# A change to a kernel

A Trainium2 kernel in raw Bass for eight cores. Each change is traced through the code before it is run; then its result is given, and at the end why.

## The inputs

From the reference program:

~~~python
kernel_name = 'mk_adj_preln_d1_adj_r2_3fd27f'
_drawn_inputs = setup_inputs
def setup_inputs(seed: int=0):
    np.random.seed(seed)
    _w = jnp.asarray
    def _rec_inputs():
        import jax
        import jax.numpy as jnp
        _gk = jax.random.key(seed)
        x = -9.29e-06 + 0.01 * jax.random.normal(jax.random.fold_in(_gk, 1), (8192, 128), jnp.float32)
        _a = jax.random.bernoulli(jax.random.fold_in(_gk, 2), 0.000976562, (8192, 8192))
        _af = _a.astype(jnp.float32)
        adj = _af
        return (x, adj)
    x, adj = _rec_inputs()
    def _L0_gnn_setup():
        import jax, jax.numpy as jnp
        import numpy as np
        N = 2048
        IN_C = 128
        OUT_C = 128
        H = 4
        D = OUT_C // H
        C_CURV = 1.0
        EPS = 1e-15
        MAX_TANH_ARG = 1.0 - 1e-05
        NEG_INF = -1e+30
        def logmap0(x, c):
            sqrt_c = jnp.sqrt(c)
            xn = jnp.maximum(jnp.linalg.norm(x, axis=-1, keepdims=True), EPS)
            arg = jnp.minimum(sqrt_c * xn, MAX_TANH_ARG)
            return jnp.arctanh(arg) * x / (sqrt_c * xn)
        def expmap0(v, c):
            sqrt_c = jnp.sqrt(c)
            vn = jnp.maximum(jnp.linalg.norm(v, axis=-1, keepdims=True), EPS)
            return jnp.tanh(sqrt_c * vn) * v / (sqrt_c * vn)
        key = jax.random.key(seed)
        k_x, k_adj, k_w, k_al, k_ar = jax.random.split(key, 5)
        x = 0.01 * jax.random.normal(k_x, (N, IN_C), dtype=jnp.float32)
        adj = (jax.random.uniform(k_adj, (N, N)) < 0.004).astype(jnp.float32)
        lim_w = float(np.sqrt(6.0 / (IN_C + OUT_C)))
        W = jax.random.uniform(k_w, (OUT_C, IN_C), minval=-lim_w, maxval=lim_w, dtype=jnp.float32)
        lim_a = float(np.sqrt(6.0 / (H + D)))
        a_l = jax.random.uniform(k_al, (H, D), minval=-lim_a, maxval=lim_a, dtype=jnp.float32)
        a_r = jax.random.uniform(k_ar, (H, D), minval=-lim_a, maxval=lim_a, dtype=jnp.float32)
        bias = jnp.zeros((OUT_C,), dtype=jnp.float32)
        return {'x': x, 'adj': adj, 'W': W, 'a_l': a_l, 'a_r': a_r, 'bias': bias}
    _L0_gnn_all = _L0_gnn_setup()
    _L0_gnn_in = {k: v for k, v in _L0_gnn_all.items() if k in ('W', 'a_l', 'a_r', 'bias')}
    del _L0_gnn_all
    return {'x': x, 'adj': adj, 'L0_gnn_W': _L0_gnn_in['W'], 'L0_gnn_a_l': _L0_gnn_in['a_l'], 'L0_gnn_a_r': _L0_gnn_in['a_r'], 'L0_gnn_bias': _L0_gnn_in['bias']}
def setup_inputs(seed=0):
    import zlib
    import numpy as np
    out = dict(_drawn_inputs(seed))
    spreads = {'L0_gnn_bias': (0.0, 0.1)}
    factors = {}
    for name, (base, spread) in spreads.items():
        noise = np.random.default_rng([zlib.crc32(name.encode()), seed]).standard_normal(out[name].shape)
        drawn = base * np.exp(spread * noise) if base else spread * noise
        out[name] = jnp.asarray(drawn.astype(out[name].dtype))
    for name, factor in factors.items():
        out[name] = (out[name] * factor).astype(out[name].dtype)
    return out
~~~

## The kernel

This version passes the check below. Parts that the changes do not touch are left out, as marked.

~~~python
from contextlib import ExitStack
import concourse.bass as bass
from concourse import mybir
P = 128
ALU = mybir.AluOpType
ACT = mybir.ActivationFunctionType
AX = mybir.AxisListType.X
F32 = mybir.dt.float32
BF16 = mybir.dt.bfloat16
I32 = mybir.dt.int32
U32 = mybir.dt.uint32
NCORES = 8
HEADS = 4
BITS = 8
SEG = 64
SLOTS = 24
NEAR = 12
# ... lines 18 to 20 left out
RING = 4
# ... lines 22 to 27 left out
class Steps:
    def __init__(self, eng, sem):
        self.eng, self.sem, self.n = eng, sem, 0
    def done(self, ins):
        self.n += 1
        ins.then_inc(self.sem, 1)
        return self.n
    def wait(self):
        self.eng.wait_ge(self.sem, self.n)
# ... lines 37 to 43 stand in the diff
    OWN = adj.shape[0] // P
    WORDS = N // BITS
    NCH = N // CHUNK
    BPC = CHUNK // WORDS
    CHUNKS = OWN * NCH
    NSEG = WORDS // SEG
    CANDS = NSEG * 8
# ... lines 51 to 60 stand in the diff
    OVER = SLOTS - NEAR
    FARW = OVER + HEADS + 1
# ... lines 63 to 80 stand in the diff
        def ps(name, shape, dt=F32):
            return ctx.enter_context(nc.psum_tensor(name, shape, dt))
        def sem(name):
            return ctx.enter_context(nc.semaphore(name))
        ident = sb("ident", [P, P])
# ... lines 86 to 90 left out
        headsel = sb("headsel", [P, HEADS])
        biasb = sb("biasb", [P, D])
        neg_tiny = sb("neg_tiny", [P, 1])
        ltri = sb("ltri", [P, P], BF16)
        allones = sb("allones", [P, P], BF16)
        iota_e = sb("iota_e", [P, P])
        zeros = sb("zeros", [P, OWN], BF16)
        ones = sb("ones", [P, 1])
        acol = sb("acol", [P, 2])
        ablk = sb("ablk", [P, 2 * HEADS])
# ... lines 101 to 121 stand in the diff
        spare = sb("spare", [P, CANDS])
# ... lines 123 to 135 left out
        far = sb("far", [P, OWN, FARW])
        more = sb("more", [P, OWN], BF16)
        moref = sb("moref", [P, OWN])
# ... lines 139 to 144 stand in the diff
        dest = sb("dest", [P, OWN])
# ... lines 146 to 150 left out
        vel = sb("vel", [P, HEADS])
        vlg = sb("vlg", [P, OVER + 1, HEADS])
        vprob = sb("vprob", [P, OVER + 1, HEADS])
# ... lines 154 to 164 left out
        flagrow = sb("flagrow", [1, OWN])
# ... lines 166 to 175 stand in the diff
        d_z, d_sig = GGflat[:, 4096:4096 + D], GGflat[:, 4224:4224 + D]
        d_row = GGflat[:, 4352:4357]
        keys = ps("keys", [P, 2, WORDS])
        po = ps("po", [P, 2, 512])
        pt = ps("pt", [P, 2, 512])
        x_landed = [sem(f"x_landed{i}") for i in range(NPIECE)]
        w_landed = sem("w_landed")
        const_landed = sem("const_landed")
        adj_landed = [sem(f"adj_landed{i}") for i in range(ADJ_RING)]
        tiny_set = sem("tiny_set")
        rows_finite = sem("rows_finite")
        w_turned = sem("w_turned")
        a_spread = sem("a_spread")
# ... lines 189 to 196 stand in the diff
        root_ready = sem("root_ready")
        arg_ready = sem("arg_ready")
        logs_ready = sem("logs_ready")
# ... lines 200 to 207 stand in the diff
        keys_read = sem("keys_read")
# ... lines 209 to 215 left out
        weighted = sem("weighted")
# ... lines 217 to 226 left out
        x_moved = sem("x_moved")
# ... lines 228 to 233 stand in the diff
        gated = sem("gated")
# ... lines 235 to 247 left out
        d_block = sem("d_block")
# ... lines 249 to 255 left out
        d_ask = [sem(f"d_ask{k}") for k in range(3)]
# ... lines 257 to 272 stand in the diff
            return eng.value_load(anyi[0:1, 0:1], min_val=0, max_val=OWN)
        def po_of(quad):
            return po if quad % 2 == 0 else keys[:, 1, :].rearrange("p (b n) -> p b n", b=2)
# ... lines 276 to 312 stand in the diff
            sp.wait_ge(out_stored, 16 * OVERFLOW)
            sp.wait_ge(scattered, 16)
            with sp.If(any_flagged(sp) > 0):
                for t in range(OWN):
                    sp.wait_ge(d_tile, 2 * t + 1)
                    sp.dma_start(d_pen, adj[t * P:(t + 1) * P, :]).then_inc(d_adj, 16)
                    sp.wait_ge(d_tile, 2 * t + 2)
                    sp.dma_start(out[t * P:(t + 1) * P, :], d_z).then_inc(d_stored, 16)
                    sp.wait_ge(d_stored, 16 * t + 16)
# ... lines 322 to 345 stand in the diff
                for k in range(index.shape[1]):
                    nc.gpsimd.indirect_dma_start(
                        buf[:, k, :], None, table, bass.IndirectOffsetOnAxis(ap=index[:, k:k + 1], axis=0),
                        bounds_check=N - 1, oob_is_err=False).then_inc(done, 16)
            for t in range(OWN):
                pool.wait_ge(lists_ready, t + 1)
                if t >= RING:
                    pool.wait_ge(summed, t - RING + 1)
# ... lines 354 to 356 left out
            pool.wait_ge(summed, OWN - RING + 1)
# ... lines 358 to 367 stand in the diff
                .then_inc(vpool_step, 1)
# ... lines 369 to 378 left out
        def _(act):
            def sign(n):
                act.wait_ge(adj_landed[n % ADJ_RING], 16 * (n // ADJ_RING + 1))
                if n >= SIGN_RING:
                    act.wait_ge(packed, n - SIGN_RING + 1)
                nc.scalar.activation(signs[:, n % SIGN_RING, :], adjbuf[:, n % ADJ_RING, :], ACT.Sign,
                                     bias=neg_tiny[:, :]).then_inc(signed, 1)
            def roots(part):
# ... lines 387 to 393 stand in the diff
                act.wait_ge(arg_ready, part + 1)
                nc.scalar.activation(sm[:, 3, t0:t1], sm[:, 1, t0:t1], ACT.Ln, bias=1.0, scale=1.0) \
# ... lines 396 to 424 stand in the diff
                for h in range(HEADS):
                    here = slice(h * HD, (h + 1) * HD)
                    last = nc.scalar.activation(ends[:, t, here], po[:, t % 2, here], ACT.Copy,
                                                scale=rden[:, t, h:h + 1])
                last.then_inc(sums_kept, 1)
# ... lines 430 to 436 stand in the diff
                    keep_sums(t - LAG - 2)
# ... lines 438 to 440 left out
            def gates(group):
                t0, t1 = GROUPS[group]
                act.wait_ge(o_ready, group + 1)
                nc.scalar.activation(gate[:, t0:t1, :], o[:, t0:t1, :], ACT.Sigmoid).then_inc(gate_ready, 1)
# ... lines 445 to 476 left out
            with act.If(any_flagged(act) > 0):
                with act.Fori(0, OWN):
# ... lines 479 to 482 left out
                    for k, (dst, src, func) in enumerate(((d_sig, d_z, ACT.Sigmoid),
# ... lines 484 to 486 left out
                        act.sem_clear(d_ask[k])
# ... lines 488 to 499 stand in the diff
                    if t >= 2:
                        pe.wait_ge(keys_read, t - 1)
                    for half in range(WORDS // 512):
                        nc.tensor.matmul(keys[:, t % 2, half * 512:(half + 1) * 512], onesrow[:, :],
                                         posrow[:, half * 512:(half + 1) * 512], start=True, stop=False)
                pe.wait_ge(signed, n + 1)
                for k in range(BPC):
                    for half in range(WORDS // 512):
                        at = k * WORDS + half * 512
                        last = nc.tensor.matmul(keys[:, t % 2, half * 512:(half + 1) * 512],
                                                packw[:, c * BPC + k, :], signs[:, n % SIGN_RING, at:at + 512],
# ... lines 511 to 543 stand in the diff
                    pe.wait_ge(sums_kept, t - 1)
                pe.wait_ge(weighted, t + 1)
# ... lines 546 to 557 left out
            def move(dst, src):
# ... lines 559 to 565 stand in the diff
# ... lines 566 to 569 left out
            move(pt[:, 1, V_FAR:V_FAR + FARW], lambda j: far[:, j, :]).then_inc(lists_moved, 1)
# ... lines 571 to 579 left out
            with pe.If(any_flagged(pe) > 0):
                with pe.Fori(0, OWN):
                    with pe.Fori(0, T):
# ... lines 583 to 594 left out
                        last.then_inc(d_turned, 1)
# ... lines 596 to 600 left out
                        last.then_inc(d_sums, 1)
        @block.vector
        def _(dve):
            V = nc.vector
# ... lines 605 to 618 stand in the diff
                    st.done(V.bn_stats(bn[:, t, :], X[:, t, :]))
# ... lines 620 to 639 stand in the diff
                sd, rn = root[:, 0, t0:t1], root[:, 1, t0:t1]
                n, arg, lm, lp, a2, poly, tmp, sumsq = (sm[:, k, t0:t1] for k in range(8))
                if stage == 0:
                    st.done(V.tensor_tensor(tmp, s[1], s[4], ALU.subtract))
                    st.step(V.tensor_tensor(sumsq, s[2], s[5], ALU.add))
                    st.step(V.scalar_tensor_tensor(tmp, tmp, D / 4, tmp, ALU.mult, ALU.mult))
                    st.step(V.tensor_tensor(sumsq, sumsq, tmp, ALU.add))
                    V.tensor_scalar(var[:, t0:t1], sumsq, 1.0 / D, EPS_LN, ALU.mult, ALU.add).then_inc(var_ready, 1)
                elif stage == 1:
                    dve.wait_ge(root_ready, 2 * part + 2)
                    st.step(V.reciprocal(sd, sd))
                    st.step(V.tensor_tensor(n, rn, sd, ALU.mult))
                    st.step(V.tensor_scalar(n, n, EPS_NORM, None, ALU.max))
                    V.tensor_scalar(arg, n, MAX_TANH_ARG, None, ALU.min).then_inc(arg_ready, 1)
                    st.step(V.reciprocal(n, n))
                    st.done(V.tensor_tensor(n, n, sd, ALU.mult))
                    dve.wait_ge(arg_ready, part + 1)
                    st.step(V.tensor_tensor(a2, arg, arg, ALU.mult))
                    st.step(V.tensor_scalar(poly, a2, 1.0 / 9, 1.0 / 7, ALU.mult, ALU.add))
                    st.step(V.tensor_tensor(poly, poly, a2, ALU.mult))
                    for c in (1.0 / 5, 1.0 / 3):
                        st.step(V.scalar_tensor_tensor(poly, poly, c, a2, ALU.add, ALU.mult))
                    st.step(V.scalar_tensor_tensor(poly, poly, 1.0, arg, ALU.add, ALU.mult))
                else:
                    dve.wait_ge(logs_ready, 2 * part + 2)
                    st.step(V.tensor_tensor(lp, lp, lm, ALU.subtract))
# ... lines 666 to 676 stand in the diff
                for s in range(NSEG):
                    last = V.max(cand[:, t, 8 * s:8 * s + 8], keys[:, t % 2, s * SEG:(s + 1) * SEG])
                last.then_inc(keys_read, 1)
# ... lines 680 to 711 left out
            def weigh_logits(t):
                L = lg[:, t % 2, :, :]
                near = L[:, 0:NEAR, :]
# ... lines 715 to 721 stand in the diff
                largest = ends[:, t:t + 1, D:D + HEADS]
                att.step(V.tensor_reduce(ends[:, t, D:D + HEADS], L.rearrange("p k h -> p h k"), AX, ALU.max))
                V.tensor_tensor(L, L, largest.broadcast_to([P, NEAR + 1, HEADS]), ALU.subtract) \
                    .then_inc(logits_ready, 1)
            def weigh_rows(t):
                b = t % 2
                den = ends[:, t, D + HEADS:FW]
# ... lines 729 to 741 stand in the diff
                step(V.tensor_reduce(dst, G[:, t % RING, 0:slots, 0:D].rearrange("p k c -> p c k"), AX, ALU.add))
                step(V.tensor_tensor(dst, dst, one_more, ALU.add))
# ... lines 744 to 746 left out
                return V.tensor_tensor(by_head(dst), by_head(dst), along(rden[:, t, :], HD), ALU.mult)
# ... lines 748 to 757 stand in the diff
                    summed_at = st.n
# ... lines 759 to 787 stand in the diff
                extract(t)
# ... lines 789 to 874 left out
            vfar = vlg[:, 0:OVER, :]
            near_max, near_den = pt[:, 0, D:D + HEADS], pt[:, 0, D + HEADS:FW]
# ... lines 877 to 883 stand in the diff
            step(V.tensor_reduce(vmax[:, :], vlg[:, :, :].rearrange("p k h -> p h k"), AX, ALU.max))
            V.tensor_tensor(vlg[:, :, :], vlg[:, :, :], vmax[:, :].unsqueeze(1).broadcast_to([P, OVER + 1, HEADS]),
# ... lines 886 to 897 stand in the diff
# ... lines 898 to 908 left out
            with dve.If(any_flagged(dve) > 0):
# ... lines 910 to 914 left out
                def alone(ins):
                    ins.then_inc(d_step, 1)
                    dve.wait_ge(d_step, 1)
                    dve.sem_clear(d_step)
# ... lines 919 to 922 left out
                with dve.Fori(0, OWN) as t:
# ... lines 924 to 942 stand in the diff
                        alone(V.tensor_tensor(rescale_log, oldmax, newmax, ALU.subtract))
                        alone(V.tensor_copy(oldmax, newmax))
                        V.tensor_tensor(L, L, along(newmax, P), ALU.subtract).then_inc(d_logits, 1)
# ... lines 946 to 972 left out
def kernel(x, adj, L0_gnn_W, L0_gnn_a_l, L0_gnn_a_r, L0_gnn_bias):
# ... lines 974 to 977 left out
    N = 8192
    MINE = N // NCORES
    OWN = MINE // P
    W = N // BITS
# ... lines 982 to 984 left out
    consts = {
        "ident": np.eye(P, dtype=np.float32),
        "packw": packw.astype(ml_dtypes.bfloat16),
# ... lines 988 to 993 stand in the diff
        "iota_e": np.ascontiguousarray(np.broadcast_to(np.arange(P, dtype=np.float32), (P, P))),
    }
    x, adj = np.asarray(x), np.asarray(adj)
    shared = {"W": L0_gnn_W, "a_l": L0_gnn_a_l, "a_r": L0_gnn_a_r, "bias": L0_gnn_bias, **consts}
    shared = {f"in_{name}": np.ascontiguousarray(a) for name, a in shared.items()}
    feeds = []
# ... lines 1000 to 1007 stand in the diff
    args.append(nc.dram_tensor("out", (MINE, P), F32, kind="ExternalOutput").ap())
# ... lines 1009 to 1011 left out
~~~

## The check

Each version is built for the chip and then run in the instruction-level simulator with its race detector on. The run must end, and the outputs must be finite and agree with the reference within bounds. A version can fail by a data race, a semaphore race, a deadlock, NaN or inf, wrong values, a read of memory that it has not written, or a refusal by the build. The simulator fills memory that was never written with NaN and refuses most reads of bytes that still belong to an earlier tile.

## Change 1, to the kernel above

~~~diff
--- before.py
+++ after.py
@@ -37,7 +37,7 @@
     def step(self, ins):
         self.done(ins)
         self.wait()
-def build(nc, x, adj, W, a_l, a_r, bias, ident_d, packw_d, posrow_d, onesrow_d, selfid_d, headsel_d, ltri_d,
+def build(nc, x, adj, W, a_l, a_r, bias, ident_d, packw_d, posrow_d, onesrow_d, selfid_d, selfent_d, headsel_d, ltri_d,
           allones_d, iota_e_d, out):
     N, D = x.shape
     T = N // P
@@ -51,10 +51,11 @@
     HD = D // HEADS
     ROW = D + HEADS
     RW = ROW + HEADS
+    HW = ROW + 1
     QUADS = T // 4
     PIECE = 8
     NPIECE = T // PIECE
-    C_RING, SQ_RING = 4, 2
+    RT_RING, SQ_RING = 8, 2
     EXPO = 127 * WORDS
     ENTRIES = PEEL * SLOTS
     NEAR_ROUNDS = -(-NEAR // 8)
@@ -63,18 +64,15 @@
     PAD = 4.0 * EXPO
     FW = D + 2 * HEADS
     LAST = OWN - 1
-    PARTS = ((0, 32), (32, 64))
+    PARTS = ((0, 48), (48, 64))
     GROUPS = ((0, OWN // 2), (OWN // 2, OWN), (OWN, OWN + 1))
     EARLY, LATE, OVERFLOW = range(len(GROUPS))
-    SIGN_AFTER_QUAD = (5, 6, 7, 8, 9, 10, 11, 12)
-    ROOTS_AFTER_QUAD, LOGS_AFTER_QUAD = (7, 13), 9
-    STORES_AFTER_CHUNK = (17, 18)
-    POOL_PIECES = 5
+    ROOTS_AFTER_QUAD, LOGS_AFTER_QUAD = 13, 15
     V_POOL = 4
     V_FAR, V_X = 16, 256
     LAG = 3
     SUMS_AT, KEEP_AT, PROBS_AT = 1, NCH // 2, NCH - 2
-    table = nc.dram_tensor("table", (N, ROW), F32, kind="Internal").ap()
+    table = nc.dram_tensor("table", (N, HW), F32, kind="Internal").ap()
     with ExitStack() as ctx:
         def sb(name, shape, dt=F32):
             return ctx.enter_context(nc.sbuf_tensor(name, shape, dt))
@@ -101,21 +99,21 @@
         wraw = sb("wraw", [P, D])
         waug = sb("waug", [P, RW])
         X = sb("X", [P, T, D])
-        rT_own = sb("rT_own", [P, OWN, P])
-        H = sb("H", [P, T, RW])
+        r_own = sb("r_own", [P, OWN, D])
+        H = sb("H", [P, T, HW])
+        own_el = sb("own_el", [P, OWN, HEADS])
         bn = sb("bn", [P, T, 6])
-        mean = sb("mean", [P, T])
+        nmean = sb("nmean", [P, T])
         var = sb("var", [P, T])
         norm2 = sb("norm2", [P, T])
         root = sb("root", [P, 2, T])
         sm = sb("sm", [P, 8, T])
-        factor = sb("factor", [P, T])
-        GG = sb("GG", [P, RING * NEAR, ROW])
+        GG = sb("GG", [P, RING * NEAR, HW])
         G = GG[:, :, :].rearrange("p (b k) r -> p b k r", b=RING)
         GGflat = GG[:, :, :].rearrange("p k r -> p (k r)")
-        SPAN = PIECE * D
-        centred = GGflat[:, 0:C_RING * SPAN].rearrange("p (b t c) -> p b t c", b=C_RING, c=D)
-        squares = GGflat[:, C_RING * SPAN:(C_RING + SQ_RING) * SPAN].rearrange("p (b t c) -> p b t c", b=SQ_RING, c=D)
+        rTs = GGflat[:, 0:RT_RING * 4 * P].rearrange("p (b n) -> p b n", b=RT_RING)
+        squares = GGflat[:, RT_RING * 4 * P:RT_RING * 4 * P + SQ_RING * PIECE * D] \
+            .rearrange("p (b t c) -> p b t c", b=SQ_RING, c=D)
         adjbuf = sb("adjbuf", [P, ADJ_RING, CHUNK])
         signs = sb("signs", [P, SIGN_RING, CHUNK], BF16)
         cand = sb("cand", [P, OWN + 1, CANDS])
@@ -139,6 +137,8 @@
         selfl = sb("selfl", [P, OWN, HEADS])
         lg = sb("lg", [P, 2, NEAR + 1, HEADS])
         prob = sb("prob", [P, 2, NEAR + 1, HEADS])
+        pg = sb("pg", [P, NEAR, HEADS])
+        vpg = sb("vpg", [P, OVER, HEADS])
         ends = sb("ends", [P, OWN, FW])
         rden = sb("rden", [P, OWN + 1, HEADS])
         selfp = sb("selfp", [P, 2, D])
@@ -166,10 +166,11 @@
         anyflag = sb("anyflag", [1, 1])
         anyi = sb("anyi", [1, 1], I32)
         d_pen = adjbuf[:, 0:NCH, :].rearrange("p c n -> p (c n)")
+        d_pen3 = d_pen.rearrange("p (q b) -> p b q", b=T)
         d_l = GGflat[:, 0:HEADS * P + HEADS]
         d_p = GGflat[:, 1024:1024 + HEADS * P + HEADS]
         d_pT = GGflat[:, 2048:2048 + HEADS * P]
-        d_h = GGflat[:, 3072:3072 + RW]
+        d_h = GGflat[:, 3072:3072 + ROW]
         d_offdiag = GGflat[:, 3328:3328 + P]
         d_acc = GGflat[:, 3584:3584 + D]
         d_small = GGflat[:, 3840:3840 + 5 * HEADS].rearrange("p (k h) -> p k h", h=HEADS)
@@ -189,8 +190,9 @@
         waug_ready = sem("waug_ready")
         prep_step = sem("prep_step")
         means_ready = sem("means_ready")
-        centred_ready = sem("centred_ready")
-        relu_squared = sem("relu_squared")
+        relu_ready = sem("relu_ready")
+        squared = sem("squared")
+        ident_landed = sem("ident_landed")
         var_ready = sem("var_ready")
         turned = sem("turned")
         rT_ready = sem("rT_ready")
@@ -200,8 +202,6 @@
         factors_ready = sem("factors_ready")
         projected = sem("projected")
         h_kept = sem("h_kept")
-        scaled_pool = sem("scaled_pool")
-        scaled = sem("scaled")
         table_stored = sem("table_stored")
         signed = sem("signed")
         packed = sem("packed")
@@ -228,6 +228,7 @@
         vlogits_ready = sem("vlogits_ready")
         vprobs_ready = sem("vprobs_ready")
         vpool_step = sem("vpool_step")
+        vweights_ready = sem("vweights_ready")
         vpool_ready = sem("vpool_ready")
         o_ready = sem("o_ready")
         gate_ready = sem("gate_ready")
@@ -257,16 +258,15 @@
         d_answer = sem("d_answer")
         d_tile = sem("d_tile")
         d_stored = sem("d_stored")
-        x_t = x.rearrange("(t p) c -> p t c", p=P)
+        x_t = x.rearrange("(p t) c -> p (t c)", t=T)
         out_t = out.rearrange("(t p) c -> p t c", p=P)
-        table_t = table.rearrange("(t p) c -> p t c", p=P)
+        table_t = table.rearrange("(p t) c -> p (t c)", t=T)
         def by_head(ap):
             return ap.rearrange("p (h d) -> p h d", h=HEADS)
         def along(ap, n):
             return ap.unsqueeze(2).broadcast_to([ap.shape[0], ap.shape[1], n])
-        def rT(quad):
-            where = rT_own if quad < OWN // 4 else X
-            return where[:, 4 * quad:4 * quad + 4, :].rearrange("p t n -> p (t n)")
+        def r_of(t):
+            return r_own[:, t, :] if t < OWN else X[:, t, :]
         def any_flagged(eng):
             eng.wait_ge(any_ready, 1)
             eng.nop(nofuse=True)
@@ -276,37 +276,29 @@
         block = ctx.enter_context(nc.Block())
         @block.sync
         def _(sp):
-            for i in range(NPIECE):
-                here = slice(i * PIECE, (i + 1) * PIECE)
-                sp.dma_start(X[:, here, :], x_t[:, here, :]).then_inc(x_landed[i], 16)
-                if i == 0:
-                    for dst, src in ((wraw[:, :], W), (acol[:, 0:1], a_r.rearrange("h (d u) -> (h d) u", u=1)),
-                                     (acol[:, 1:2], a_l.rearrange("h (d u) -> (h d) u", u=1)),
-                                     (ident[:, :], ident_d), (headsel[:, :], headsel_d)):
-                        sp.dma_start(dst, src).then_inc(w_landed, 16)
+            def load(i):
+                sp.dma_start(X[:, i * PIECE:(i + 1) * PIECE, :].rearrange("p t c -> p (t c)"),
+                             x_t[:, i * PIECE * D:(i + 1) * PIECE * D]).then_inc(x_landed[i], 16)
+            load(0)
+            sp.dma_start(ident[:, :], ident_d).then_inc(ident_landed, 16)
+            load(1)
+            for dst, src in ((wraw[:, :], W), (acol[:, 0:1], a_r.rearrange("h (d u) -> (h d) u", u=1)),
+                             (acol[:, 1:2], a_l.rearrange("h (d u) -> (h d) u", u=1)),
+                             (headsel[:, :], headsel_d)):
+                sp.dma_start(dst, src).then_inc(w_landed, 16)
+            for i in range(2, NPIECE):
+                load(i)
             for dst, src in ((packw[:, :, :], packw_d), (posrow[:, :], posrow_d), (onesrow[:, :], onesrow_d),
-                             (selfid[:, :], selfid_d), (ltri[:, :], ltri_d), (allones[:, :], allones_d),
-                             (iota_e[:, :], iota_e_d),
+                             (selfid[:, :], selfid_d), (selfent[:, :], selfent_d), (ltri[:, :], ltri_d),
+                             (allones[:, :], allones_d), (iota_e[:, :], iota_e_d),
                              (biasb[:, :], bias.unsqueeze(0).broadcast_to([P, D]))):
                 sp.dma_start(dst, src).then_inc(const_landed, 16)
-            def store(pieces):
-                for i in pieces:
-                    here = slice(i * PIECE, (i + 1) * PIECE)
-                    if i < POOL_PIECES:
-                        sp.wait_ge(scaled_pool, i + 1)
-                    else:
-                        sp.wait_ge(scaled, i - POOL_PIECES + 1)
-                    sp.dma_start(table_t[:, here, :], H[:, here, 0:ROW]).then_inc(table_stored, 16)
             for n in range(CHUNKS):
                 t, c = divmod(n, NCH)
                 if n >= ADJ_RING:
                     sp.wait_ge(signed, n - ADJ_RING + 1)
                 sp.dma_start(adjbuf[:, n % ADJ_RING, :], adj[t * P:(t + 1) * P, c * CHUNK:(c + 1) * CHUNK]) \
                     .then_inc(adj_landed[n % ADJ_RING], 16)
-                if n == STORES_AFTER_CHUNK[0]:
-                    store(range(NPIECE // 2))
-                if n == STORES_AFTER_CHUNK[1]:
-                    store((*range(POOL_PIECES, NPIECE), *range(NPIECE // 2, POOL_PIECES)))
             for group, (t0, t1) in enumerate(GROUPS[:OVERFLOW]):
                 sp.wait_ge(out_ready, group + 1)
                 sp.dma_start(out_t[:, t0:t1, :], o[:, t0:t1, :]).then_inc(out_stored, 16)
@@ -322,24 +314,14 @@
                     sp.sem_inc(d_answer, 1)
         @block.gpsimd
         def _(pool):
-            def centre(i):
-                here = slice(i * PIECE, (i + 1) * PIECE)
-                pool.wait_ge(means_ready, i + 1)
-                if i >= C_RING:
-                    pool.wait_ge(turned, (i - C_RING + 1) * PIECE // 4)
-                    pool.wait_ge(relu_squared, i - C_RING + 1)
-                nc.gpsimd.tensor_tensor(centred[:, i % C_RING, :, :], X[:, here, :], along(mean[:, here], D),
-                                        ALU.subtract).then_inc(centred_ready, 1)
-            def scale(i):
-                here = slice(i * PIECE, (i + 1) * PIECE)
-                pool.wait_ge(factors_ready, 1 if i < NPIECE // 2 else 2)
+            nc.gpsimd.memset(GGflat[:, RT_RING * 4 * P + SQ_RING * PIECE * D:], 0.0).then_inc(rows_finite, 1)
+            for i in range(NPIECE):
+                part = next(k for k, (t0, t1) in enumerate(PARTS) if (i + 1) * PIECE <= t1)
+                pool.wait_ge(factors_ready, part + 1)
                 pool.wait_ge(h_kept, (i + 1) * PIECE // 4)
-                nc.gpsimd.tensor_tensor(H[:, here, 0:RW], H[:, here, 0:RW], along(factor[:, here], RW), ALU.mult) \
-                    .then_inc(scaled_pool, 1)
-            for i in range(NPIECE):
-                centre(i)
-            for i in range(POOL_PIECES):
-                scale(i)
+                nc.gpsimd.dma_start(table_t[:, i * PIECE * HW:(i + 1) * PIECE * HW],
+                                    H[:, i * PIECE:(i + 1) * PIECE, :].rearrange("p t c -> p (t c)")) \
+                    .then_inc(table_stored, 16)
             pool.wait_ge(table_stored, 16 * NPIECE)
             pool.wait_ge(rows_finite, 1)
             def fetch(buf, index, done):
@@ -358,10 +340,10 @@
             pool.nop(nofuse=True)
             fetch(G[:, OWN % RING, :, :], vidx[:, :], v_gathered)
             pool.wait_ge(v_gathered, 16 * OVER)
-            pool.wait_ge(vprobs_ready, 1)
+            pool.wait_ge(vweights_ready, 1)
             slots = G[:, OWN % RING, OVER - V_POOL:OVER, 0:D]
             rows, half = slots.rearrange("p k (h d) -> p k h d", h=HEADS), V_POOL // 2
-            nc.gpsimd.tensor_tensor(rows, rows, vprob[:, OVER - V_POOL:OVER, :].unsqueeze(3)
+            nc.gpsimd.tensor_tensor(rows, rows, vpg[:, OVER - V_POOL:OVER, :].unsqueeze(3)
                                     .broadcast_to([P, V_POOL, HEADS, HD]), ALU.mult).then_inc(vpool_step, 1)
             pool.wait_ge(vpool_step, 1)
             nc.gpsimd.tensor_tensor(slots[:, 0:half, :], slots[:, 0:half, :], slots[:, half:, :], ALU.add) \
@@ -387,7 +369,7 @@
                 t0, t1 = PARTS[part]
                 act.wait_ge(var_ready, part + 1)
                 nc.scalar.activation(root[:, 0, t0:t1], var[:, t0:t1], ACT.Sqrt).then_inc(root_ready, 1)
-                act.wait_ge(relu_squared, t1 // PIECE)
+                act.wait_ge(squared, t1 // PIECE)
                 nc.scalar.activation(root[:, 1, t0:t1], norm2[:, t0:t1], ACT.Sqrt).then_inc(root_ready, 1)
             def logs(part):
                 t0, t1 = PARTS[part]
@@ -396,29 +378,41 @@
                     .then_inc(logs_ready, 1)
                 nc.scalar.activation(sm[:, 2, t0:t1], sm[:, 1, t0:t1], ACT.Ln, bias=1.0, scale=-1.0) \
                     .then_inc(logs_ready, 1)
+            def relu(quad):
+                act.wait_ge(means_ready, quad * 4 // PIECE + 1)
+                for t in range(4 * quad, 4 * quad + 4):
+                    last = nc.scalar.activation(r_of(t), X[:, t, :], ACT.Relu, bias=nmean[:, t:t + 1])
+                last.then_inc(relu_ready, 1)
+            def keep_turned(quad):
+                act.wait_ge(turned, quad + 1)
+                if quad >= RT_RING:
+                    act.wait_ge(projected, quad - RT_RING + 1)
+                nc.scalar.copy(rTs[:, quad % RT_RING, :], pt[:, quad % 2, :]).then_inc(rT_ready, 1)
             def keep_rows(quad):
                 act.wait_ge(projected, quad + 1)
-                nc.scalar.copy(H[:, 4 * quad:4 * quad + 4, :].rearrange("p (b t) c -> p b (t c)", b=2),
-                               po_of(quad)[:, :, 0:2 * RW]).then_inc(h_kept, 1)
+                here = slice(4 * quad, 4 * quad + 4)
+                got = po_of(quad)[:, :, 0:2 * RW].rearrange("p b (t c) -> p b t c", t=2)
+                if quad < OWN // 4:
+                    nc.scalar.copy(own_el[:, here, :].rearrange("p (b t) c -> p b t c", b=2), got[:, :, :, ROW:RW])
+                nc.scalar.copy(H[:, here, 0:ROW].rearrange("p (b t) c -> p b t c", b=2), got[:, :, :, 0:ROW]) \
+                    .then_inc(h_kept, 1)
             act.wait_ge(tiny_set, 1)
-            n_signed = 0
             for quad in range(QUADS):
-                act.wait_ge(turned, quad + 1)
-                nc.scalar.activation(rT(quad), pt[:, quad % 2, :], ACT.Relu).then_inc(rT_ready, 1)
-                if quad == ROOTS_AFTER_QUAD[1]:
-                    roots(1)
-                if quad >= 2:
-                    keep_rows(quad - 2)
-                if quad == ROOTS_AFTER_QUAD[0]:
+                relu(quad)
+                if quad >= 1:
+                    keep_turned(quad - 1)
+                if quad >= 3:
+                    keep_rows(quad - 3)
+                if quad == ROOTS_AFTER_QUAD:
                     roots(0)
                 if quad == LOGS_AFTER_QUAD:
                     logs(0)
-                if quad in SIGN_AFTER_QUAD:
-                    sign(n_signed)
-                    n_signed += 1
-            logs(1)
+            keep_turned(QUADS - 1)
+            keep_rows(QUADS - 3)
+            roots(1)
             keep_rows(QUADS - 2)
             keep_rows(QUADS - 1)
+            logs(1)
             def keep_sums(t):
                 act.wait_ge(summed, t + 1)
                 act.wait_ge(rden_ready, t + 1)
@@ -430,7 +424,7 @@
             def probs(t):
                 act.wait_ge(logits_ready, t + 1)
                 nc.scalar.activation(prob[:, t % 2, :, :], lg[:, t % 2, :, :], ACT.Exp).then_inc(probs_ready, 1)
-            for n in range(n_signed, CHUNKS):
+            for n in range(CHUNKS):
                 sign(n)
                 t, c = divmod(n, NCH)
                 if c == KEEP_AT and t - LAG - 2 >= 0:
@@ -488,12 +482,12 @@
                         nc.scalar.activation(dst, src, func).then_inc(d_probs, 1)
         @block.tensor
         def _(pe):
-            pe.wait_ge(w_landed, 16 * 5)
-            nc.tensor.transpose(pt[:, 0, 0:P], wraw[:, :], ident[:, :]).then_inc(w_turned, 1)
-            pe.wait_ge(a_spread, 1)
-            nc.tensor.matmul(pt[:, 1, 0:2 * HEADS], wraw[:, :], ablk[:, :], start=True, stop=True) \
-                .then_inc(w_turned, 1)
-            pe.wait_ge(waug_ready, 1)
+            def turn_weights():
+                pe.wait_ge(w_landed, 16 * 4)
+                nc.tensor.transpose(po[:, 0, 0:P], wraw[:, :], ident[:, :]).then_inc(w_turned, 1)
+                pe.wait_ge(a_spread, 1)
+                nc.tensor.matmul(po[:, 1, 0:2 * HEADS], wraw[:, :], ablk[:, :], start=True, stop=True) \
+                    .then_inc(w_turned, 1)
             def pack(n):
                 t, c = divmod(n, NCH)
                 if c == 0:
@@ -511,33 +505,31 @@
                                                 start=False, stop=(c * BPC + k == BITS - 1))
                 last.then_inc(packed, 1)
             def turn(quad):
-                pe.wait_ge(centred_ready, quad * 4 // PIECE + 1)
+                pe.wait_ge(relu_ready, quad + 1)
                 if quad >= 2:
                     pe.wait_ge(rT_ready, quad - 1)
                 for j in range(4):
-                    t = quad * 4 + j
-                    last = nc.tensor.transpose(pt[:, quad % 2, j * P:(j + 1) * P],
-                                               centred[:, t // PIECE % C_RING, t % PIECE, :], ident[:, :])
+                    last = nc.tensor.transpose(pt[:, quad % 2, j * P:(j + 1) * P], r_of(quad * 4 + j), ident[:, :])
                 last.then_inc(turned, 1)
             def project(quad):
                 pe.wait_ge(rT_ready, quad + 1)
                 if quad >= 2:
                     pe.wait_ge(h_kept, quad - 1)
+                width = RW if quad < OWN // 4 else ROW
                 for j in range(4):
-                    last = nc.tensor.matmul(po_of(quad)[:, j // 2, j % 2 * RW:(j % 2 + 1) * RW],
-                                            rT(quad)[:, j * P:(j + 1) * P], waug[:, :], start=True, stop=True)
+                    last = nc.tensor.matmul(po_of(quad)[:, j // 2, j % 2 * RW:j % 2 * RW + width],
+                                            rTs[:, quad % RT_RING, j * P:(j + 1) * P], waug[:, 0:width],
+                                            start=True, stop=True)
                 last.then_inc(projected, 1)
-            n_packed = 0
+            pe.wait_ge(ident_landed, 16)
             turn(0)
+            turn_weights()
+            pe.wait_ge(waug_ready, 1)
             for quad in range(QUADS):
                 if quad + 1 < QUADS:
                     turn(quad + 1)
                 project(quad)
-                if quad == SIGN_AFTER_QUAD[0]:
-                    pe.wait_ge(const_landed, 16 * 8)
-                if quad in SIGN_AFTER_QUAD:
-                    pack(n_packed)
-                    n_packed += 1
+            pe.wait_ge(const_landed, 16 * 9)
             pe.wait_ge(h_kept, QUADS)
             def sums(t):
                 if t >= 2:
@@ -559,7 +551,7 @@
                 for j in range(OWN):
                     last = nc.tensor.matmul(dst, place[:, j, :], src(j), start=(j == 0), stop=(j == OWN - 1))
                 return last
-            for n in range(n_packed, CHUNKS):
+            for n in range(CHUNKS):
                 pack(n)
                 t, c = divmod(n, NCH)
                 if c == SUMS_AT and t - LAG - 2 >= 0:
@@ -605,14 +597,18 @@
             V.memset(zeros[:, :], 0.0)
             V.memset(ones[:, :], 1.0)
             V.memset(neg_tiny[:, :], -1.1754944e-38).then_inc(tiny_set, 1)
-            V.memset(GGflat[:, (C_RING + SQ_RING) * SPAN:], 0.0).then_inc(rows_finite, 1)
             st = Steps(dve, prep_step)
             dec = Steps(dve, dec_step)
             att = Steps(dve, att_step)
-            dve.wait_ge(w_landed, 16 * 5)
-            V.tensor_scalar(ablk[:, 0:HEADS], headsel[:, :], acol[:, 0:1], None, ALU.mult)
-            V.tensor_scalar(ablk[:, HEADS:2 * HEADS], headsel[:, :], acol[:, 1:2], None, ALU.mult) \
-                .then_inc(a_spread, 1)
+            def spread_a():
+                dve.wait_ge(w_landed, 16 * 4)
+                V.tensor_scalar(ablk[:, 0:HEADS], headsel[:, :], acol[:, 0:1], None, ALU.mult)
+                V.tensor_scalar(ablk[:, HEADS:2 * HEADS], headsel[:, :], acol[:, 1:2], None, ALU.mult) \
+                    .then_inc(a_spread, 1)
+            def keep_weights():
+                dve.wait_ge(w_turned, 2)
+                V.tensor_copy(waug[:, 0:D], po[:, 0, 0:P])
+                V.tensor_copy(waug[:, D:RW], po[:, 1, 0:2 * HEADS]).then_inc(waug_ready, 1)
             def statistics(i):
                 dve.wait_ge(x_landed[i], 16)
                 for t in range(i * PIECE, (i + 1) * PIECE):
@@ -620,20 +616,20 @@
             def sum_means(i):
                 here = slice(i * PIECE, (i + 1) * PIECE)
                 dve.wait_ge(prep_step, st.n)
-                st.done(V.tensor_tensor(mean[:, here], bn[:, here, 1], bn[:, here, 4], ALU.add))
+                st.done(V.tensor_tensor(nmean[:, here], bn[:, here, 1], bn[:, here, 4], ALU.add))
             def halve_means(i, summed_at):
                 here = slice(i * PIECE, (i + 1) * PIECE)
                 dve.wait_ge(prep_step, summed_at)
-                V.tensor_scalar(mean[:, here], mean[:, here], 0.5, None, ALU.mult).then_inc(means_ready, 1)
+                V.tensor_scalar(nmean[:, here], nmean[:, here], -0.5, None, ALU.mult).then_inc(means_ready, 1)
             def square(i):
-                dve.wait_ge(centred_ready, i + 1)
                 if i >= SQ_RING:
-                    dve.wait_ge(relu_squared, i - SQ_RING + 1)
-                for t in range(PIECE):
-                    row = centred[:, i % C_RING, t, :]
-                    last = V.scalar_tensor_tensor(squares[:, i % SQ_RING, t, :], row, 0.0, row, ALU.max, ALU.mult,
-                                                  accum_out=norm2[:, i * PIECE + t:i * PIECE + t + 1])
-                last.then_inc(relu_squared, 1)
+                    dve.wait_ge(squared, i - SQ_RING + 1)
+                for quad in range(i * PIECE // 4, (i + 1) * PIECE // 4):
+                    dve.wait_ge(relu_ready, quad + 1)
+                    for t in range(4 * quad, 4 * quad + 4):
+                        last = V.scalar_tensor_tensor(squares[:, i % SQ_RING, t % PIECE, :], r_of(t), 1.0, r_of(t), ALU.mult, ALU.mult,
+                                                      accum_out=norm2[:, t:t + 1])
+                last.then_inc(squared, 1)
             def factors(part, stage):
                 t0, t1 = PARTS[part]
                 s = [bn[:, t0:t1, k] for k in range(6)]
@@ -666,11 +662,7 @@
                     st.step(V.scalar_tensor_tensor(poly, lp, -0.5, poly, ALU.mult, ALU.add))
                     st.step(V.scalar_tensor_tensor(poly, arg, 0.1, poly, ALU.is_lt, ALU.mult))
                     st.step(V.scalar_tensor_tensor(lp, lp, 0.5, poly, ALU.mult, ALU.add))
-                    V.tensor_tensor(factor[:, t0:t1], lp, n, ALU.mult).then_inc(factors_ready, 1)
-            def scale(i):
-                here = slice(i * PIECE, (i + 1) * PIECE)
-                V.tensor_tensor(H[:, here, 0:RW], H[:, here, 0:RW], along(factor[:, here], RW), ALU.mult) \
-                    .then_inc(scaled, 1)
+                    V.tensor_tensor(H[:, t0:t1, ROW], lp, n, ALU.mult).then_inc(factors_ready, 1)
             def extract(t):
                 dve.wait_ge(packed, (t + 1) * NCH)
                 dve.nop(nofuse=True)
@@ -715,7 +707,8 @@
                 att.done(V.tensor_copy(L[:, NEAR:NEAR + 1, :], selfl[:, t:t + 1, :]))
                 dve.wait_ge(gathered[t], 16 * NEAR)
                 att.step(V.tensor_tensor(near, G[:, t % RING, :, D:ROW],
-                                         H[:, t:t + 1, ROW:RW].broadcast_to([P, NEAR, HEADS]), ALU.add))
+                                         G[:, t % RING, :, ROW:HW].broadcast_to([P, NEAR, HEADS]), ALU.mult))
+                att.step(V.tensor_tensor(near, near, own_el[:, t:t + 1, :].broadcast_to([P, NEAR, HEADS]), ALU.add))
                 att.step(V.scalar_tensor_tensor(near, near, 0.2, near, ALU.mult, ALU.max))
                 att.step(V.scalar_tensor_tensor(near, pads[:, t, :].unsqueeze(2).broadcast_to([P, NEAR, HEADS]),
                                                 NEG / PAD, near, ALU.mult, ALU.add))
@@ -729,13 +722,14 @@
                 dve.wait_ge(probs_ready, t + 1)
                 pr = prob[:, b, :, :]
                 att.done(V.tensor_reduce(den, pr.rearrange("p k h -> p h k"), AX, ALU.add))
+                att.step(V.tensor_tensor(pg[:, :, :], pr[:, 0:NEAR, :],
+                                         G[:, t % RING, :, ROW:HW].broadcast_to([P, NEAR, HEADS]), ALU.mult))
                 if t >= 2:
                     dve.wait_ge(summed, t - 1)
                 rows = G[:, t % RING, :, 0:D].rearrange("p k (h d) -> p k h d", h=HEADS)
-                V.tensor_tensor(rows, rows, pr[:, 0:NEAR, :].unsqueeze(3).broadcast_to([P, NEAR, HEADS, HD]),
-                                ALU.mult)
-                V.tensor_tensor(by_head(selfp[:, b, :]), by_head(H[:, t, 0:D]), along(pr[:, NEAR, :], HD), ALU.mult) \
-                    .then_inc(weighted, 1)
+                V.tensor_tensor(rows, rows, pg[:, :, :].unsqueeze(3).broadcast_to([P, NEAR, HEADS, HD]), ALU.mult)
+                V.scalar_tensor_tensor(by_head(selfp[:, b, :]), by_head(H[:, t, 0:D]), H[:, t, ROW:HW],
+                                       along(pr[:, NEAR, :], HD), ALU.mult, ALU.mult).then_inc(weighted, 1)
                 dve.wait_ge(att_step, att.n)
                 V.reciprocal(rden[:, t, :], den).then_inc(rden_ready, 1)
             def add_up(t, dst, slots, one_more, step, and_more=None):
@@ -748,10 +742,14 @@
             statistics(0)
             sum_means(0)
             halve_means(0, st.n)
-            dve.wait_ge(w_turned, 2)
-            V.tensor_copy(waug[:, 0:D], pt[:, 0, 0:P])
-            V.tensor_copy(waug[:, D:RW], pt[:, 1, 0:2 * HEADS]).then_inc(waug_ready, 1)
-            for i in range(1, NPIECE + 1):
+            statistics(1)
+            sum_means(1)
+            summed_at = st.n
+            spread_a()
+            halve_means(1, summed_at)
+            square(0)
+            keep_weights()
+            for i in range(2, NPIECE + 1):
                 if i < NPIECE:
                     statistics(i)
                     sum_means(i)
@@ -759,29 +757,26 @@
                 square(i - 1)
                 if i < NPIECE:
                     halve_means(i, summed_at)
-                if i == NPIECE // 2:
+                if i == NPIECE - 2:
                     factors(0, 0)
-                if i == NPIECE // 2 + 2:
+                if i == NPIECE - 1:
                     factors(0, 1)
-                if i == NPIECE - 1:
-                    factors(0, 2)
-                if i == NPIECE:
-                    factors(1, 0)
-            dve.wait_ge(const_landed, 16 * 8)
-            st.step(V.tensor_scalar(selfent[:, :], selfid[:, :], EXPO - 1.0, None, ALU.add))
+            factors(1, 0)
+            factors(0, 2)
             factors(1, 1)
-            extract(0)
             factors(1, 2)
             dve.wait_ge(factors_ready, 2)
-            dve.wait_ge(h_kept, QUADS)
-            for i in range(POOL_PIECES, NPIECE):
-                scale(i)
+            dve.wait_ge(h_kept, OWN // 4)
+            dve.wait_ge(const_landed, 16 * 9)
+            own_factor = H[:, 0:OWN, ROW:HW].broadcast_to([P, OWN, HEADS])
+            st.step(V.tensor_tensor(selfl[:, :, :], H[:, 0:OWN, D:ROW], own_el[:, :, :], ALU.add))
+            st.step(V.tensor_tensor(selfl[:, :, :], selfl[:, :, :], own_factor, ALU.mult))
+            st.step(V.scalar_tensor_tensor(selfl[:, :, :], selfl[:, :, :], 0.2, selfl[:, :, :], ALU.mult, ALU.max))
+            st.step(V.tensor_tensor(own_el[:, :, :], own_el[:, :, :], own_factor, ALU.mult))
+            st.done(V.tensor_copy(far[:, :, OVER:OVER + HEADS], own_el[:, :, :]))
+            st.done(V.tensor_copy(far[:, :, OVER + HEADS], selfid[:, :]))
+            extract(0)
             decode(0)
-            dve.wait_ge(scaled_pool, 1)
-            st.step(V.tensor_tensor(selfl[:, :, :], H[:, 0:OWN, D:ROW], H[:, 0:OWN, ROW:RW], ALU.add))
-            st.step(V.scalar_tensor_tensor(selfl[:, :, :], selfl[:, :, :], 0.2, selfl[:, :, :], ALU.mult, ALU.max))
-            st.done(V.tensor_copy(far[:, :, OVER:OVER + HEADS], H[:, 0:OWN, ROW:RW]))
-            st.done(V.tensor_copy(far[:, :, OVER + HEADS], selfid[:, :]))
             for t in range(1, OWN):
                 if t >= LAG + 1:
                     weigh_rows(t - LAG - 1)
@@ -877,7 +872,8 @@
             dve.wait_ge(ends_moved, 1)
             st.done(V.tensor_copy(vlg[:, OVER, :], near_max))
             dve.wait_ge(v_gathered, 16 * OVER)
-            step(V.tensor_tensor(vfar, VG[:, :, D:ROW], vel[:, :].unsqueeze(1).broadcast_to([P, OVER, HEADS]), ALU.add))
+            step(V.tensor_tensor(vfar, VG[:, :, D:ROW], VG[:, :, ROW:HW].broadcast_to([P, OVER, HEADS]), ALU.mult))
+            step(V.tensor_tensor(vfar, vfar, vel[:, :].unsqueeze(1).broadcast_to([P, OVER, HEADS]), ALU.add))
             step(V.scalar_tensor_tensor(vfar, vfar, 0.2, vfar, ALU.mult, ALU.max))
             step(V.scalar_tensor_tensor(vfar, vpads[:, :].unsqueeze(2).broadcast_to([P, OVER, HEADS]),
                                         NEG / PAD, vfar, ALU.mult, ALU.add))
@@ -886,12 +882,15 @@
                             ALU.subtract).then_inc(vlogits_ready, 1)
             scales(LATE)
             dve.wait_ge(vprobs_ready, 1)
+            V.tensor_tensor(vpg[:, :, :], vprob[:, 0:OVER, :], VG[:, :, ROW:HW].broadcast_to([P, OVER, HEADS]),
+                            ALU.mult).then_inc(vweights_ready, 1)
             near_weight = vprob[:, OVER, :]
             step(V.tensor_tensor(near_weight, near_weight, near_den, ALU.mult))
             st.done(V.tensor_reduce(vden[:, :], vprob[:, :, :].rearrange("p k h -> p h k"), AX, ALU.add))
+            dve.wait_ge(vweights_ready, 1)
             mine = OVER - V_POOL
             rows = VG[:, 0:mine, 0:D].rearrange("p k (h d) -> p k h d", h=HEADS)
-            st.done(V.tensor_tensor(rows, rows, vprob[:, 0:mine, :].unsqueeze(3).broadcast_to([P, mine, HEADS, HD]),
+            st.done(V.tensor_tensor(rows, rows, vpg[:, 0:mine, :].unsqueeze(3).broadcast_to([P, mine, HEADS, HD]),
                                     ALU.mult))
             st.done(V.tensor_tensor(by_head(vnear[:, :]), by_head(pt[:, 0, 0:D]), along(near_weight, HD), ALU.mult))
             dve.wait_ge(prep_step, st.n)
@@ -924,19 +923,21 @@
                     V.drain().then_inc(d_tile, 1)
                     answered(d_adj, 16)
                     alone(V.tensor_scalar(d_pen, d_pen, 0.0, NEG, ALU.is_le, ALU.mult))
-                    alone(V.tensor_tensor(d_pen[:, bass.ds(t * P, P)], d_pen[:, bass.ds(t * P, P)], d_offdiag,
-                                          ALU.mult))
+                    alone(V.tensor_tensor(d_pen3[:, bass.ds(t, 1), :], d_pen3[:, bass.ds(t, 1), :],
+                                          d_offdiag.unsqueeze(1), ALU.mult))
                     alone(V.tensor_copy(oldmax.unsqueeze(1), selfl[:, bass.ds(t, 1), :]))
                     alone(V.memset(dsum, 0.0))
                     alone(V.memset(d_acc, 0.0))
                     with dve.Fori(0, T) as b:
-                        V.tensor_copy(d_h.unsqueeze(1), H[:, bass.ds(b, 1), 0:RW]).then_inc(d_block, 1)
+                        V.tensor_tensor(d_h.unsqueeze(1), H[:, bass.ds(b, 1), 0:ROW],
+                                        H[:, bass.ds(b, 1), ROW:HW].broadcast_to([P, 1, ROW]), ALU.mult) \
+                            .then_inc(d_block, 1)
                         answered(d_bcast)
                         alone(V.tensor_tensor(L, po[:, 0, :].rearrange("p (h n) -> p h n", h=HEADS),
-                                              H[:, bass.ds(t, 1), ROW:RW].rearrange("p u h -> p (u h)").unsqueeze(2)
+                                              own_el[:, bass.ds(t, 1), :].rearrange("p u h -> p (u h)").unsqueeze(2)
                                               .broadcast_to([P, HEADS, P]), ALU.add))
                         alone(V.scalar_tensor_tensor(L, L, 0.2, L, ALU.mult, ALU.max))
-                        alone(V.tensor_tensor(L, L, d_pen[:, bass.ds(b * P, P)].unsqueeze(1)
+                        alone(V.tensor_tensor(L, L, d_pen3[:, bass.ds(b, 1), :]
                                               .broadcast_to([P, HEADS, P]), ALU.add))
                         alone(V.tensor_reduce(dmax, L, AX, ALU.max))
                         alone(V.tensor_tensor(newmax, oldmax, dmax, ALU.max))
@@ -988,6 +989,7 @@
         "posrow": np.stack([np.full(W, (2 ** BITS - 1) / 2), (pos // 32 * 32) / W, (pos % 32) / W]).astype(ml_dtypes.bfloat16),
         "onesrow": np.ones((3, P), ml_dtypes.bfloat16),
         "selfid": (np.arange(P)[:, None] + P * np.arange(OWN)[None, :] + 1).astype(np.float32),
+        "selfent": (127 * W + np.arange(P)[:, None] * (N // P) + np.arange(OWN)[None, :]).astype(np.float32),
         "headsel": (np.arange(P)[:, None] // (P // HEADS) == np.arange(HEADS)[None, :]).astype(np.float32),
         "ltri": np.triu(np.ones((P, P)), 1).astype(ml_dtypes.bfloat16),
         "allones": np.ones((P, P), ml_dtypes.bfloat16),
@@ -1000,8 +1002,10 @@
     for core in range(NCORES):
         lo, hi = core * MINE, (core + 1) * MINE
         mine = adj[lo:hi]
-        feeds.append({"in_x": np.concatenate([x[lo:], x[:lo]], axis=0),
-                      "in_adj": np.concatenate([mine[:, lo:], mine[:, :lo]], axis=1), **shared})
+        nodes = np.concatenate([x[lo:], x[:lo]], axis=0).reshape(N // P, P, P)
+        edges = np.concatenate([mine[:, lo:], mine[:, :lo]], axis=1).reshape(MINE, N // P, P)
+        feeds.append({"in_x": np.ascontiguousarray(nodes.transpose(1, 0, 2)).reshape(N, P),
+                      "in_adj": np.ascontiguousarray(edges.transpose(0, 2, 1)).reshape(MINE, N), **shared})
     nc = bacc.Bacc("TRN2", target_bir_lowering=False, num_devices=NCORES)
     args = [nc.dram_tensor(name, a.shape, mybir.dt.from_np(a.dtype), kind="ExternalInput").ap()
             for name, a in feeds[0].items()]
~~~

### Trace

1. Hunks in order.
   - The signature gains `selfent_d`. `HW = ROW + 1` = 133, `RT_RING` = 8, PARTS = (0,48),(48,64), and the table is (N, 133).
   - Buffers: `r_own`, H of width 133, `own_el`, `nmean`, `pg` and `vpg`. `rTs` and `squares` lie in GGflat, and `d_pen3` views adjbuf.
   - Semaphores: `relu_ready`, `squared`, `ident_landed` and `vweights_ready` come; the centre and scale ones go.
   - The x and table views become "(p t)". SP loads 4 weight tensors, ident apart, and 9 constants. Pool does the memset and the table stores.
   - ACT does relu, turned copies and row copies. PE turns the weights through `po`, and packs only after preparation.
   - DVE is reordered. The factor goes into column 132 of H and is applied after the gather. The dense path and the host layout follow.

2. Do the host layout and the indices agree? `nodes.transpose(1, 0, 2)` puts node 128t+p in row 64p+t. `edges.transpose(0, 2, 1)` puts column 128t+p at 64p+t. `x_t` and `table_t` use the same row 64p+t. `selfent` = 127·1024 + 64p + t. The old value was EXPO + (p+128t), that is EXPO + column, so the new one keeps that meaning. The largest own column is 127·64+7 = 8135, so the self entry now spans all eight bits. The value 138183 is exact in fp32. The decode lines are left out. Output rows still use `selfid` and the "(t p)" order. The feed order selfid, selfent, headsel, ltri matches the signature.

3. Do the spaces fit? GGflat has 48·133 = 6384 columns. `rTs` takes 0:4096, `squares` 4096:6144, and the memset 6144:6384. All of them are written: 8 ring slots by ACT, 2 by DVE, and the tail by Pool. Out-of-range gathers therefore leave finite data, factor column included. SBUF change in floats: H −192, `factor` −64, GG +48, `own_el` +32, `pg` +48, `vpg` +48, which is a decrease. PSUM stays at 4+2+2 banks.

4. DMA counts. `w_landed`: W, two acol columns and headsel, against `16 * 4`. `const_landed`: packw, posrow, onesrow, selfid, selfent, ltri, allones, iota_e and biasb are 9, against `16 * 9` on PE and DVE. ident has its own wait on PE. DVE meets it through `w_turned`. Each wait asks for the full total, as the Trainium skill's DMA page requires.

5. Does the start deadlock? DVE: statistics(0), means_ready 1, statistics(1), spread_a, means_ready 2. square(0) then needs relu_ready 2. ACT relu(0) and relu(1) need only means_ready 1, and both precede keep_turned(0). PE: turn(0) needs relu_ready 1. turn_weights then needs a_spread, which was issued before square(0). keep_weights copies `po`, and waug_ready precedes project(0), the next writer of `po`. The chain closes.

6. Middle trips. PE turn(2) waits rT_ready 1, and keep_turned(0) runs in ACT's quad 1. project(2) waits h_kept 1, from keep_rows(0) in quad 3, after keep_turned(2), which needs only turn(2). relu(4) needs means_ready 3. DVE i=2 runs square(1), needing relu_ready 4, before halve_means(2), and relu(3) needs only means_ready 2. So no cycle forms. keep_turned(8) waits projected 1, so slot 0 has been read.

7. The tail. At i=6 DVE gives squared 6, means_ready 7 and var_ready 1. ACT quad 13 needs means_ready 7, then roots(0) needs squared 48//8 = 6. At i=7 square(6) needs relu_ready 14, issued before roots(0). factors(0,1) needs root_ready 2. logs(0) in quad 15 needs arg_ready 1, and relu(15) comes earlier, so square(7) gets its 16. PE: project(14) needs h_kept 13 (keep_rows(12), quad 15). project(15) needs h_kept 14 (keep_rows(13)), which needs projected 14. roots(1) needs var_ready 2 and squared 8, and DVE gives both before it blocks in factors(0,2) or factors(1,1). logs(1) needs arg_ready 2 from factors(1,1). This finishes.

8. PSUM banks. Transposes alternate pt banks, with rT_ready quad−1 guarding reuse. `po_of` alternates two bank pairs, guarded by h_kept quad−1. Every project matmul has start=True and no accumulation, so clearing its sibling's bits is harmless. The narrower 132-column output still starts at j%2·136, and ACT reads only `0:ROW` for those quads. Quads 0 and 1 write all 136, and only these read `ROW:RW`. Packing into keys follows `pe.wait_ge(h_kept, QUADS)`.

9. Who orders H and the table? Pool waits factors_ready of the piece's part and h_kept 2(i+1). Pieces 0 to 5 take part 1's count, pieces 6 and 7 the second. The DVE write of column 132 and the ACT writes of 0:132 are different bytes, though interleaved. Gathers wait for 128 on `table_stored`. That also orders them after every read of `rTs` (h_kept implies projected) and every write of `squares` (factors_ready 2 follows roots(1), which follows squared 8).

10. In-place relu: ACT overwrites X[:, t] for t ≥ 8. bn_stats of that piece completed before means_ready, through `dve.wait_ge(prep_step, st.n)`. Own X stays for the residual. square reads after relu_ready; PE only reads. The value relu(x−mean) matches the old centred-then-relu form, and its squared sum is the same norm2.

11. Is the algebra kept? The near logit is (gathered e)·(gathered factor) + own_el, where own_el has been multiplied by the own factor. selfl is (both unscaled terms)·factor, taken before own_el is rescaled, with a step between. `pg` = prob·factor multiplies the unscaled rows. The self row uses the [P,1] scalar `H[:, t, ROW:HW]`, a legal pointer scalar. The denominator uses plain prob. The far copies take the scaled own_el. All agree.

12. Is the single `pg` buffer overwritten too early? The step wait orders its write before the read. The next tile's write follows the previous read on DVE, with the `att.step` waits of that tile's `weigh_logits` between them. No write can be seen by the older read. `vpg` is read by Pool and DVE after vweights_ready. Only columns 0:D of VG change in place, so its factor column is safe.

13. own_el is read by DVE after h_kept 2. The first ACT copy has no increment, but ACT is strict FIFO and the second copy increments; ablk uses the same form.

14. Dense path: `d_pen3` maps column 64q+b to [b, q], so block b holds nodes 128b+q. The off-diagonal mask on block t hits q = p. d_h takes 132 columns scaled by the factor, and own_el replaces the old a_l columns. It is consistent.

15. Weighing: no printed line fails. The riskiest access is the gather into GG over `rTs` and `squares`, closed by `pool.wait_ge(table_stored, 16 * NPIECE)` behind factors_ready and h_kept. What remains is the left-out decode with self entries beyond bit 0, and the interleaved writes in H. The forecast is a pass.

Verdict before the run: it passes the check (chance of passing: 85 in 100).

### Result

The version passed the check. It also gave the right result on a Trainium2 chip.

## Why change 1 passed

A near version failed with a data race:

~~~text
RaceCondition: Single-core race (core 0)
WRITE(junk) without proper synchronization with prior op WRITE(junk) which is DVE instruction #26, but this WRITE is only synchronized with DVE instructions through #22.
Prior Instruction I-1768 : DVE TensorScalarPtr wait:S[relu_ready]>=1 out=[dt.float32@junk_set:[[128, 128], [1, 128]], dt.float32@norm2_set:[[64, 128], [1, 1]]] in=[dt.float32@r_own_set:[[1024, 128], [1, 128]], 1, dt.float32@r_own_set:[[1024, 128], [1, 128]]] op0=AluOpType.mult reverse0=False op1=AluOpType.mult reverse1=False apply_transpose=False is_tensor_scalar_addr=False is_scalar_tensor_tensor=True is_tensor_tensor_scan=False negate_second_output=False 
[cut]
~~~

From that version to this one:

~~~diff
--- before.py
+++ after.py
@@ -56,5 +56,5 @@
     PIECE = 8
     NPIECE = T // PIECE
-    RT_RING = 8
+    RT_RING, SQ_RING = 8, 2
     EXPO = 127 * WORDS
     ENTRIES = PEEL * SLOTS
@@ -103,5 +103,4 @@
         H = sb("H", [P, T, HW])
         own_el = sb("own_el", [P, OWN, HEADS])
-        junk = sb("junk", [P, D])
         bn = sb("bn", [P, T, 6])
         nmean = sb("nmean", [P, T])
@@ -114,4 +113,6 @@
         GGflat = GG[:, :, :].rearrange("p k r -> p (k r)")
         rTs = GGflat[:, 0:RT_RING * 4 * P].rearrange("p (b n) -> p b n", b=RT_RING)
+        squares = GGflat[:, RT_RING * 4 * P:RT_RING * 4 * P + SQ_RING * PIECE * D] \
+            .rearrange("p (b t c) -> p b t c", b=SQ_RING, c=D)
         adjbuf = sb("adjbuf", [P, ADJ_RING, CHUNK])
         signs = sb("signs", [P, SIGN_RING, CHUNK], BF16)
@@ -314,5 +315,5 @@
         @block.gpsimd
         def _(pool):
-            nc.gpsimd.memset(GGflat[:, RT_RING * 4 * P:], 0.0).then_inc(rows_finite, 1)
+            nc.gpsimd.memset(GGflat[:, RT_RING * 4 * P + SQ_RING * PIECE * D:], 0.0).then_inc(rows_finite, 1)
             for i in range(NPIECE):
                 part = next(k for k, (t0, t1) in enumerate(PARTS) if (i + 1) * PIECE <= t1)
@@ -622,8 +623,10 @@
                 V.tensor_scalar(nmean[:, here], nmean[:, here], -0.5, None, ALU.mult).then_inc(means_ready, 1)
             def square(i):
+                if i >= SQ_RING:
+                    dve.wait_ge(squared, i - SQ_RING + 1)
                 for quad in range(i * PIECE // 4, (i + 1) * PIECE // 4):
                     dve.wait_ge(relu_ready, quad + 1)
                     for t in range(4 * quad, 4 * quad + 4):
-                        last = V.scalar_tensor_tensor(junk[:, :], r_of(t), 1.0, r_of(t), ALU.mult, ALU.mult,
+                        last = V.scalar_tensor_tensor(squares[:, i % SQ_RING, t % PIECE, :], r_of(t), 1.0, r_of(t), ALU.mult, ALU.mult,
                                                       accum_out=norm2[:, t:t + 1])
                 last.then_inc(squared, 1)
~~~

The place where this could most easily have broken is the unused product of `square`. The near version wrote every row's product to one buffer, `junk[:, :]`. The message reports a WRITE to junk against an earlier WRITE to junk by DVE instruction #26, while the later write is synchronized only through #22. The prior operation is the `scalar_tensor_tensor` that waits on `relu_ready` >= 1. The rows within a quad have no wait between them, so the detector rejects the repeated writes even though both are on DVE. That rule comes from the message.

This version writes `squares[:, i % SQ_RING, t % PIECE, :]`. A piece therefore has eight separate rows, and two pieces fill 16. The first reuse is in `square(2)`, after `dve.wait_ge(squared, i - SQ_RING + 1)` has asked for 1. The increment sits on the last of piece 0's eight row operations. `square(7)` asks for 6, which covers piece 5, the previous user of its slot.

The ring lies in GGflat columns 4096 to 6144. The Pool memset starts at 6144, so it does not touch the ring. The gathers into GG come after `pool.wait_ge(table_stored, 16 * NPIECE)`, behind `factors_ready` 2 and so behind `squared` 8.

Nothing printed reads `junk`, and `norm2` has its own column per row. Harm on a chip from the near version is therefore unlikely, but that was not run.

The trace in hindsight. The forecast was right. Steps 3 and 9 placed `squares` at 4096:6144 and ordered the gathers behind `squared` 8. Steps 5 to 7 closed the start, middle and tail against deadlock.

The reuse of a `squares` row by a later piece was not traced. Neither the eight separate rows nor `dve.wait_ge(squared, i - SQ_RING + 1)` was quoted. The near version had neither, and it failed already between rows of its first piece. Step 12 examined `pg` for a write after a read but not for a write after a write; the `att.step` waits cover that.

The decode in step 2 rested on left-out lines. The pass settles it for the tested inputs, and it also settles the doubt about interleaved bytes in H as far as the check goes.

To carry over. When a kernel sends unused elementwise results to scratch beside an `accum_out`, check that consecutive DVE writes go to separate bytes and that each reuse comes after a wait that covers the earlier writer or an explicit drain, because the detector otherwise reports such a write pair even on one engine.
